# A change to a kernel

A Trainium2 kernel in raw Bass. Each change is traced through the code before it is run; then its result is given, and at the end why.

## The inputs

The reference program's inputs, by name, type and shape:

~~~text
L0_attn_x: float32 [2, 1024, 128]
L0_attn_Wg_w: float32 [128, 128]
L0_attn_Wg_b: float32 [128]
L0_attn_Wr_w: float32 [128, 128]
L0_attn_Wr_b: float32 [128]
L0_attn_Wk_w: float32 [128, 128]
L0_attn_Wk_b: float32 [128]
L0_attn_Wv_w: float32 [128, 128]
L0_attn_Wv_b: float32 [128]
L0_attn_Wo_w: float32 [128, 128]
L0_attn_Wo_b: float32 [128]
L0_attn_mg: float32 [128]
L0_attn_mr: float32 [128]
L0_attn_mk: float32 [128]
L0_attn_mv: float32 [128]
L0_attn_w: float32 [16, 8]
L0_attn_u: float32 [16, 8]
L0_ffn_Wqkv: float32 [6, 128, 3072]
L0_ffn_q_scale: float32 [6, 64]
L0_ffn_k_scale: float32 [6, 64]
L0_ffn_Wo: float32 [6, 1024, 128]
L0_ffn_ln_g: float32 [6, 128]
L0_ffn_ln_b: float32 [6, 128]
L0_ffn_W1: float32 [6, 128, 682]
L0_ffn_b1: float32 [6, 682]
L0_ffn_W2: float32 [6, 341, 128]
L0_ffn_b2: float32 [6, 128]
L0_c: float32 [2, 128]
L0_wmod: float32 [128, 768]
L1_attn_w_qkv: float32 [3072, 128]
L1_attn_w_out: float32 [128, 1024]
L1_attn_rel_bias: float32 [255, 16]
L1_ffn_gate_w: float32 [128, 8]
L1_ffn_w1: float32 [8, 128, 512]
L1_ffn_b1: float32 [8, 512]
L1_ffn_w2: float32 [8, 512, 128]
L1_ffn_b2: float32 [8, 128]
L1_c: float32 [2, 128]
L1_wmod: float32 [128, 768]
~~~

## The kernel

This version passes the check below. Parts that the changes do not touch are left out, as marked.

~~~python
from contextlib import ExitStack
import concourse.bass as bass
import concourse.mybir as mybir
F32 = mybir.dt.float32
BF16 = mybir.dt.bfloat16
F32R = mybir.dt.float32r
U32 = mybir.dt.uint32
ALU = mybir.AluOpType
ACT = mybir.ActivationFunctionType
AX = mybir.AxisListType
P = 128
B = 2
N = 1024
TOK = B * N
CH = 512
NCH = TOK // CH
PAD = 33
# ... lines 18 to 24 left out
SLOTS = TOK // BLK
INNER = HEADS * HD
FF = 341
FB = 3
FROWS = [128, 128, FF - 256]
EXPERTS = 8
EF = 512
EFB = EF // P
TB = TOK // P
LN_EPS = 1e-5
def build(nc, A, out):
    with ExitStack() as whole:
        def sb(name, shape, dt=F32, ctx=whole):
            return ctx.enter_context(nc.sbuf_tensor(name, shape, dt))
        def sem(name, ctx=whole):
            return ctx.enter_context(nc.semaphore(name))
        bank = whole.enter_context(nc.psum_tensor("bank", [P, 8, CH], F32))
        x_main = sb("x_main", [P, B, N])
        h_in = sb("h_in", [P, B, PAD + N])
        h_mid = sb("h_mid", [P, B, PAD + N])
        ident = sb("ident", [P, P])
        mean_w = sb("mean_w", [P, P])
        eps = sb("eps", [P, 1])
        mod = sb("mod", [P, 2, 6, B])
        gate_a = sb("gate_a", [P, 2, 2, B])
        def x_chunk(c):
            return x_main[:, c // 2, (c % 2) * CH:(c % 2 + 1) * CH]
# ... lines 52 to 57 left out
            s_in = sem("s_in")
# ... lines 59 to 64 left out
            def _(sp):
                sp.dma_start(c_t[:, :, :], A["c_t"]).then_inc(s_in, 16)
                sp.dma_start(wmod[:, :, :], A["wmod"]).then_inc(s_in, 16)
                sp.dma_start(x_main[:, :, :], A["x_t"]).then_inc(s_in, 16)
                sp.dma_start(ident[:, :], A["ident"]).then_inc(s_in, 16)
                sp.wait_ge(s_in, 64)
            @block.gpsimd
            def _(pool):
                pool.memset(mean_w[:, :], 1.0 / P).then_inc(s_const, 1)
                pool.memset(eps[:, :], LN_EPS).then_inc(s_const, 1)
                pool.memset(h_in[:, :, 0:PAD], 0.0).then_inc(s_const, 1)
                pool.memset(h_mid[:, :, 0:PAD], 0.0).then_inc(s_const, 1)
                pool.wait_ge(s_const, 4)
            @block.scalar
            def _(act):
                act.wait_ge(s_in, 64)
                act.activation(c_silu[:, :, :], c_t[:, :, :], ACT.Silu).then_inc(s_silu, 1)
            @block.tensor
            def _(pe):
                pe.wait_ge(s_silu, 1)
                for la in range(2):
                    for j in range(6):
                        mm = pe.matmul(bank[:, 0, (la * 6 + j) * B:(la * 6 + j + 1) * B],
                                       wmod[:, la, j * P:(j + 1) * P], c_silu[:, la, :], start=True, stop=True)
                mm.then_inc(s_mod_mm, 1)
# ... lines 90 to 120 left out
                S = type("S", (), first_sems)
# ... lines 122 to 124 left out
                    def _(pe):
                        for c in range(NCH):
                            pe.matmul(bank[:, c, :], mean_w[:, :], x_chunk(c), start=True, stop=True).then_inc(S.mean, 1)
                        for c in range(NCH):
                            pe.wait_ge(S.squared, c + 1)
                            pe.matmul(bank[:, 4 + c, :], mean_w[:, :], squares[:, c, :], start=True, stop=True)\
                              .then_inc(S.var, 1)
# ... lines 132 to 172 left out
        diff = sb("tm_diff", [P, 2, CH], ctx=ctx)
        mix = sb("tm_mix", [P, 2, 4, CH], ctx=ctx)
        gate = sb("tm_gate", [P, B, N], ctx=ctx)
# ... lines 176 to 178 left out
        acc = sb("tm_acc", [P, B, N], ctx=ctx)
        decay = sb("tm_decay", [P, 2], ctx=ctx)
        s_w = sem("s_tm_weights")
        s_wrap = sem("s_tm_wrap")
        s_diff = sem("s_tm_diff")
# ... lines 184 to 196 left out
        with nc.Block(no_gpsimd_drain=True) as block:
            @block.sync
            def _(sp):
                sp.dma_start(w[:, :, :], A["tm_w"]).then_inc(s_w, 16)
                sp.dma_start(vec[:, :], A["tm_vec"]).then_inc(s_w, 16)
                sp.dma_start(group_mean[:, :], A["group_mean"]).then_inc(s_w, 16)
                sp.wait_ge(s_w, 48)
# ... lines 204 to 246 left out
            def _(pe):
                pe.wait_ge(s_w, 48)
                for c in range(NCH):
                    if c >= 2:
                        pe.wait_ge(s_gate, c - 1)
                        pe.wait_ge(s_kv, c - 1)
                    for i in range(4):
                        pe.wait_ge(s_mix, 4 * c + i + 1)
                        pe.matmul(bank[:, 4 * (c % 2) + i, :], w[:, i, :], mix[:, c % 2, i, :],
                                  start=True, stop=True).then_inc(s_proj, 1)
# ... lines 257 to 272 left out
        with nc.Block(no_gpsimd_drain=True) as block:
# ... lines 274 to 302 left out
            def _(act):
                for c in range(NCH):
                    act.wait_ge(s_cen, c + 1)
                    act.activation(sq[:, c, :], at(recv, c), ACT.Square).then_inc(s_sq, 1)
                for c in range(NCH):
                    act.wait_ge(s_var, c + 1)
                    act.activation(dev[:, c, :], bank[:, 4 + c, :], ACT.Ln, bias=eps[:, :]).then_inc(s_ln, 1)
                for c in range(NCH):
                    act.wait_ge(s_ln, c + 1)
                    act.activation(dev[:, c, :], dev[:, c, :], ACT.Exp, scale=-0.5).then_inc(s_rstd, 1)
# ... lines 313 to 325 left out
    with nc.Block(no_gpsimd_drain=True) as block:
        @block.vector
        def _(dve):
            for c in range(NCH):
                dve.scalar_tensor_tensor(out=x_chunk(c), in0=src(c), scalar=mod[:, la, 5, c // 2:c // 2 + 1],
                                         in1=x_chunk(c), op0=ALU.mult, op1=ALU.add).then_inc(s_x, 1)
            dve.wait_ge(s_x, NCH)
def local_transformer(nc, A, sb, sem, bank, ident, mean_w, eps, h_in, h_mid, padded):
    ALL = LAYERS * SLOTS
    PAIR = 2 * BLK
    CHUNKS = ALL // 2
    BLOCKS = SLOTS // 2
    WCH = 6
    WS = 10
    with ExitStack() as ctx:
        def buf(name, shape, dt=F32):
            return sb(f"lt_{name}", shape, dt, ctx=ctx)
        w_high = buf("w_high", [P, WS, CH], F32R)
        w_low = buf("w_low", [P, WS, CH], F32R)
# ... lines 345 to 388 left out
        S = type("S", (), {n: sem(f"s_lt_{n}") for n in names})
        s_w = (S.w_even, S.w_odd)
# ... lines 391 to 404 left out
        def block(t, c, back=0, f=slice(0, P)):
# ... lines 406 to 481 left out
        with nc.Block(no_gpsimd_drain=True) as blk:
# ... lines 483 to 591 left out
                def split_low(k):
                    pool.wait_ge(S.w_high, k + 1)
                    pool.tensor_tensor(w_low[:, k % WS, :], w_raw[:, k % 2, :], w_high[:, k % WS, :].bitcast(F32),
                                       ALU.subtract).then_inc(S.w_low, 1)
# ... lines 596 to 770 left out
                def up(c, j):
                    r, m = c // BLOCKS % 2, FROWS[j]
                    if j == 0:
                        pe.wait_ge(S.f_normed, c + 1)
                    wait_free(pe, "up", c, j)
                    o = bank[0:m, turn_bank("up", c, j), :]
                    pe.matmul(o[:, 0:PAIR], w_1[:, r, FF + j * P:FF + j * P + m], f_norm[:, :], start=True, stop=True)
                    pe.matmul(o[:, PAIR:2 * PAIR], w_1[:, r, j * P:j * P + m], f_norm[:, :], start=True, stop=True)\
                      .then_inc(S.up, 1)
                def down(c):
                    pe.wait_ge(S.hidden, FB * (c + 1))
                    wait_free(pe, "down", c, 0)
                    for j in range(FB):
                        m = FROWS[j]
                        mm = pe.matmul(bank[:, turn_bank("down", c, 0), 0:PAIR], w_2[0:m, c // BLOCKS % 2, j, :],
                                       f_hid[0:m, j, :], start=j == 0, stop=j == FB - 1)
                    mm.then_inc(S.down, 1)
# ... lines 788 to 820 left out
                def split_high(k):
                    act.wait_ge(s_w[k % 2], 16 * (k // 2 + 1))
                    wait_place(act, k)
                    act.copy(w_high[:, k % WS, :], w_raw[:, k % 2, :]).then_inc(S.w_high, 1)
# ... lines 825 to 1012 left out
                    dve.scalar_tensor_tensor(out=f_hid[0:m, j, :], in0=bank[0:m, turn_bank("up", c, j), PAIR:2 * PAIR],
                                             scalar=lvec[0:m, c // BLOCKS % 2, 3 + j:4 + j], in1=f_gate[0:m, j, :],
                                             op0=ALU.add, op1=ALU.mult).then_inc(S.hidden, 1)
                def finish(c):
                    dve.wait_ge(S.down, c + 1)
                    if c % BLOCKS < BLOCKS - 1:
                        dve.wait_ge(s_x[(c + 1) % 2], 32 * ((c + 1) // 2 + 1))
                    dve.scalar_tensor_tensor(out=block(h_in, c),
                                             in0=bank[:, turn_bank("down", c, 0), 0:PAIR].rearrange("p (b t) -> p b t", b=B),
                                             scalar=lvec[:, c // BLOCKS % 2, 2:3], in1=block(h_mid, c),
                                             op0=ALU.add, op1=ALU.add).then_inc(S.ff_out, 1)
# ... lines 1024 to 1054 left out
def full_attention(nc, A, sb, sem, bank, ident, h_in, padded, x_chunk, mod):
# ... lines 1056 to 1059 left out
    UPQ = 4
    QUADS = UNITS // UPQ
    QPH = QB // UPQ
    KB = N // 32
    JW = 256
    JPH = 12
    SCALE = HD ** -0.5
    with ExitStack() as ctx:
        def buf(name, shape, dt=F32):
            return sb(f"fa_{name}", shape, dt, ctx=ctx)
# ... lines 1070 to 1096 left out
        S = type("S", (), sems)
        numbers = [s.num for s in sems.values()]
        s_w = (S.w_even, S.w_odd)
        s_wo = (S.wo_even, S.wo_odd)
        JOBS = ((1, 0), (1, 1), (1, 2), (1, 3), (0, 0), (0, 1), (2, 0), (2, 1), (2, 2), (2, 3), (0, 2), (0, 3))
# ... lines 1102 to 1152 left out
        with nc.Block(no_gpsimd_drain=True) as block:
# ... lines 1154 to 1228 left out
                def add(n):
                    pool.wait_ge(S.y, n + 1)
                    c = n // 2 % NCH
                    if n >= 2 * NCH:
                        pool.wait_ge(S.x, n - 2 * NCH + 1)
                    x = x_chunk(c)[:, n % 2 * JW:n % 2 * JW + JW]
                    pool.tensor_tensor(x, x, y[:, n % 2, :], ALU.add).then_inc(S.x, 1)
# ... lines 1236 to 1253 left out
            def _(pe):
# ... lines 1255 to 1272 left out
                def scores(u):
# ... lines 1274 to 1280 left out
                    for part in range(2):
# ... lines 1282 to 1285 left out
                        for n, (ql, kl) in enumerate(((qk_high, qk_high), (qk_high, qk_low), (qk_low, qk_high))):
                            for par in range(2):
                                f = slice(HD * par, HD * par + HD)
                                mm = pe.matmul(bank[:, 2 * par + part, :], ql[f, 0, b, q], kl[f, 1, b, k],
                                               start=n == 0, stop=n == 2 and not near)
                        if near:
# ... lines 1292 to 1295 left out
                            for n, r in enumerate((rel_high, rel_low)):
                                for par in range(2):
                                    mm = pe.matmul(bank[:, 2 * par, 0:P * (qb - 5)], anti[:, :], r[:, par, cols],
                                                   start=False, stop=n == 1)
                    mm.then_inc(S.scores, 1)
                def weigh_v(q, s):
# ... lines 1302 to 1306 left out
                    for kb in range(KB // UPQ * s, KB // UPQ * (s + 1)):
                        for a in range(4):
                            rows = slice(32 * a, 32 * a + 32)
                            for par in range(2):
                                d = slice(HD * par, HD * par + HD)
                                mm = pe.matmul(bank[d, 4 + a, 0:P].rearrange("p (u r) -> p u r", u=UPQ),
# ... lines 1313 to 1316 left out
                def spread_inverse(q):
# ... lines 1318 to 1320 left out
                    for a in range(4):
                        rows = slice(32 * a, 32 * a + 32)
                        for par in range(2):
                            d = slice(HD * par, HD * par + HD)
                            mm = pe.matmul(bank[d, 4 + a, P:2 * P].rearrange("p (u r) -> p u r", u=UPQ), mean_32[rows, :],
# ... lines 1326 to 1358 left out
            def _(act):
# ... lines 1360 to 1362 left out
                def empty_job(j):
                    half, i = j // JPH, j % JPH
                    part = JOBS[i][1]
                    if half == 0:
                        act.wait_ge(S.proj, j + 1)
                    if i in LOWS:
                        n = lows_done(half, LOWS.index(i))
                        if n >= 4:
                            act.wait_ge(S.low, n - 3)
                        act.copy(raw[:, n % 4, :], job_bank(j)).then_inc(S.raw, 1)
# ... lines 1373 to 1377 left out
                def round_job(j):
                    half, i = j // JPH, j % JPH
                    kind, part = JOBS[i]
                    if i in LOWS:
                        n = lows_done(half, LOWS.index(i))
                        act.wait_ge(S.raw, n + 1)
                        act.copy(qk_high[:, kind, half % 2, JW * part:JW * part + JW], raw[:, n % 4, :]).then_inc(S.high, 1)
                def exponent(u):
# ... lines 1386 to 1390 left out
                    if u >= 2:
                        act.wait_ge(S.turned, 2 * (u - 2) + 1)
                    act.activation(prob[:, u % 2, 0, :], bank[:, 0:2, :].rearrange("p a n -> p (a n)"), ACT.Exp,
                                   bias=neg_max[:, u % 2, 0:1], accum_out=sums[:, 0:1]).then_inc(S.probs, 1)
                    act.wait_ge(S.negmax, 2 * u + 2)
                    if u >= 2:
                        act.wait_ge(S.turned, 2 * (u - 2) + 2)
                    for part in range(2):
                        act.activation(prob[:, u % 2, 1, CH * part:CH * part + CH], bank[:, 2 + part, :], ACT.Exp,
                                       bias=neg_max[:, u % 2, 1:2], accum_out=sums[:, 1 + part:2 + part]).then_inc(S.probs, 1)
                def empty_out(n):
# ... lines 1402 to 1404 left out
                    act.activation(y[:, n % 2, :], out_bank(n), ACT.Copy, scale=mod[:, 1, 2, b:b + 1])\
                       .then_inc(S.y, 1)
                def empty_inverse(q):
                    if q >= 1:
                        act.wait_ge(S.att_t, q)
                    act.copy(inv_all[:, :, :], bank[:, 4:8, P:2 * P]).then_inc(S.inv_out, 1)
                def empty_att(q):
                    if q >= 1:
                        act.wait_ge(S.att_t, q)
                    act.copy(att[:, :, :], bank[:, 4:8, 0:P]).then_inc(S.att, 1)
                def round_rel(p):
# ... lines 1416 to 1418 left out
                    act.copy(rel_high[:, :, :], rel[:, :, :]).then_inc(S.rel_high, 1)
# ... lines 1420 to 1427 left out
                for u in STEPS:
# ... lines 1429 to 1441 left out
                    if u == 2:
                        act.wait_ge(S.load, 16)
                        act.copy(anti[:, :], anti_in[:, :]).then_inc(S.anti, 1)
# ... lines 1445 to 1449 left out
            def _(dve):
                def ready_rel(p):
                    dve.wait_ge(S.rel_in, 16 * (p + 1))
                    for par in range(2):
                        dve.tensor_scalar(rel[:, par, 0:2 * P - 1], rel[:, par, 0:2 * P - 1], rel[:, par, 2 * P - 1:2 * P],
                                          None, ALU.subtract).then_inc(S.rel, 1)
# ... lines 1456 to 1466 left out
                def turn(u):
# ... lines 1468 to 1470 left out
                    for par in range(2):
                        dve.wait_ge(S.probs, 3 * u + 1 + 2 * par)
                        dve.transpose(prob_t[:, q % 2, par, u % UPQ, :], prob[:, u % 2, par, :]).then_inc(S.turned, 1)
                def invert(q):
                    r = row_sum[:, q % 2, :, :]
                    dve.wait_ge(S.probs, 3 * UPQ * (q + 1))
                    dve.tensor_tensor(r[:, :, 1:2], r[:, :, 1:2], r[:, :, 2:3], ALU.add).then_inc(S.sums, 1)
# ... lines 1478 to 1480 left out
                    dve.reciprocal(inv_sum[:, :, :].rearrange("p a u -> p u a"), r[:, :, 0:2]).then_inc(S.inv, 1)
# ... lines 1482 to 1488 left out
                maximum(0)
                for u in STEPS:
                    s, q = u % UPQ, weighed_at(u)
                    if u + 1 < UNITS:
                        maximum(u + 1)
                    if u < UNITS:
                        turn(u)
                    if q is not None:
                        if s == 0:
                            invert(q)
                        elif s == 1:
                            turn_inverse(q)
                    if u % PER == 2 and 1 <= u // PER < PAIRS:
# ... lines 1502 to 1512 stand in the diff
        top_i = buf("top_i", [P, TB, 8], U32)
        top_f = buf("top_f", [P, TB, 8])
# ... lines 1515 to 1780 stand in the diff
    half = np.arange(0, HD, 2, dtype=f)
    inv_freq = (f(1.0) / np.power(f(10000.0), half / f(HD))).astype(f)
    t = np.arange(N, dtype=f)
    freqs = t[:, None] * inv_freq[None, :]
    base = (half + f(0.4 * HD)) / f(1.4 * HD)
    power = (t - f(N // 2)) / f(WIN // 2)
    scale = np.power(base[None, :], power[:, None]).astype(f)
    qk = np.stack([scale * f(8.0), f(1.0) / scale], 1)
    cos = np.cos(freqs)[:, None, :] * qk
    sin = np.sin(freqs)[:, None, :] * qk
    cos = np.concatenate([cos, cos], -1).astype(f)
    sin = np.concatenate([-sin, sin], -1).astype(f)
    def blocks(a):
        return np.ascontiguousarray(a.reshape(N // P, P, 2 * HD).transpose(1, 0, 2))
# ... lines 1795 to 1801 left out
    return {
        "cos": blocks(cos), "sin": blocks(sin), "mask": mask, "ident": eye,
        "anti": np.ascontiguousarray(eye[::-1]),
        "group_mean": np.kron(np.eye(P // 8, dtype=f), np.full((8, 8), 0.125, f)).astype(f),
        "iota": np.tile(np.arange(EXPERTS, dtype=f), (P, 1)),
    }
def _layout(d):
# ... lines 1809 to 1814 left out
    L = d
# ... lines 1816 to 1819 left out
    b1 = L["L0_ffn_b1"]
    w2 = np.zeros((LAYERS, P, FB, P), np.float32)
    for j in range(FB):
        m = FROWS[j]
        lv[:, 0:m, 3 + j] = b1[:, j * P:j * P + m]
        lv[:, 0:m, 6 + j] = b1[:, FF + j * P:FF + j * P + m]
        w2[:, 0:m, j, :] = L["L0_ffn_W2"][:, j * P:j * P + m, :]
# ... lines 1827 to 1830 left out
    return {
# ... lines 1832 to 1840 left out
        "lt_w1": c(L["L0_ffn_W1"]), "lt_w2": w2, "lt_vec": lv,
# ... lines 1842 to 1844 left out
        "gate_w": c(L["L1_ffn_gate_w"]), "ex_b2": c(L["L1_ffn_b2"]),
        "ex_w1": again(L["L1_ffn_w1"]),
        "ex_w2": again(L["L1_ffn_w2"].reshape(EXPERTS, EFB, P, P).transpose(0, 2, 1, 3)),
        "ex_b1": again(L["L1_ffn_b1"].reshape(EXPERTS, EFB, P).transpose(0, 2, 1)),
    }
def kernel(**inputs):
# ... lines 1851 to 1857 left out
    for name, a in host.items():
        arrays[f"in_{name}_dram"] = _np.ascontiguousarray(a)
        aps[name] = nc.dram_tensor(f"in_{name}_dram", a.shape, _mybir.dt.from_np(a.dtype), kind="ExternalInput").ap()
    o = nc.dram_tensor("out_0_dram", (B, N, P), F32, kind="ExternalOutput").ap()
# ... lines 1862 to 1864 left out
~~~

## The check

Each version is built for the chip and then run in the instruction-level simulator with its race detector on. The run must end, and the outputs must be finite and agree with the reference within bounds. A version can fail by a data race, a semaphore race, a deadlock, NaN or inf, wrong values, a read of memory that it has not written, or a refusal by the build. The simulator fills memory that was never written with NaN and refuses most reads of bytes that still belong to an earlier tile.

## Change 1, to the kernel above

~~~diff
--- before.py
+++ after.py
@@ -1502,11 +1502,13 @@
                         ready_rel(u // PER)
         nc.all_engine_barrier(sems_to_clear=range(min(numbers), max(numbers) + 1))
 def experts(nc, A, sb, sem, bank, ident, h_in, x_main, mod, out):
+    CHUNKS = EXPERTS * NCH
     with ExitStack() as ctx:
         def buf(name, shape, dt=F32):
             return sb(f"ex_{name}", shape, dt, ctx=ctx)
         gate_w = buf("gate_w", [P, EXPERTS])
-        b2 = buf("b2", [EXPERTS, P])
+        b2_rows = buf("b2_rows", [EXPERTS, P])
+        b2 = buf("b2", [P, EXPERTS])
         iota = buf("iota", [P, EXPERTS])
         logits = buf("logits", [P, TB, EXPERTS])
         top = buf("top", [P, TB, 8])
@@ -1515,266 +1517,278 @@
         pick = buf("pick", [P, 2, TB, EXPERTS])
         wt = buf("wt", [P, 4, TB])
         cw = buf("cw", [P, TB, EXPERTS])
-        cw_t = buf("cw_t", [EXPERTS, TB, P])
-        gb_diag = buf("gb_diag", [P, B, P])
-        gb_all = buf("gb_all", [P, B, P])
-        ones = buf("ones", [P, P])
-        acc = buf("acc", [P, TB, P])
+        cw_t = buf("cw_t", [EXPERTS, TOK])
+        cw_all = buf("cw_all", [P, 2, NCH, CH])
+        cw_kept = nc.dram_tensor("cw_kept", (EXPERTS, TOK), F32, kind="Internal").ap()
         w1 = buf("w1", [P, 2, EF])
         w1_high = buf("w1_high", [P, 2, EF], F32R)
         w1_low = buf("w1_low", [P, 2, EF], F32R)
-        h_high = buf("h_high", [P, B, N], F32R)
-        h_low = buf("h_low", [P, B, N], F32R)
         w2 = buf("w2", [P, 2, EFB, P])
+        w2_high = buf("w2_high", [P, 2, EFB, P], F32R)
+        w2_low = buf("w2_low", [P, 2, EFB, P], F32R)
         b1 = buf("b1", [P, 2, EFB])
-        cw_e = buf("cw_e", [P, 2, TB])
+        h_high = buf("h_high", [P, NCH, CH], F32R)
+        h_low = buf("h_low", [P, NCH, CH], F32R)
         hid = buf("hid", [P, 2, EFB, CH])
-        y = buf("y", [P, TB, P])
-        s_in = sem("s_ex_in")
-        s_w = sem("s_ex_first")
-        s_ones = sem("s_ex_ones")
-        s_lg = sem("s_ex_logits")
-        s_lo = sem("s_ex_logits_out")
-        s_top = sem("s_ex_top")
-        s_idx = sem("s_ex_index")
-        s_idf = sem("s_ex_index_f")
-        s_diff = sem("s_ex_diff")
-        s_exp = sem("s_ex_exp")
-        s_wt = sem("s_ex_wt")
-        s_cw = sem("s_ex_cw")
-        s_ct = sem("s_ex_cwt")
-        s_cto = sem("s_ex_cwt_out")
-        s_b2 = sem("s_ex_b2")
-        s_b2o = sem("s_ex_b2_out")
-        s_gb = sem("s_ex_gb")
-        s_gbm = sem("s_ex_gb_mm")
-        s_gbo = sem("s_ex_gb_out")
-        s_high = sem("s_ex_first_high")
-        s_low = sem("s_ex_first_low")
-        def split_high(act, k, done):
-            act.copy(w1_high[:, k, :], w1[:, k, :]).then_inc(done, 1)
-        def split_low(pool, k, done):
-            pool.tensor_tensor(w1_low[:, k, :], w1[:, k, :], w1_high[:, k, :].bitcast(F32), ALU.subtract).then_inc(done, 1)
-        def h_block(t):
-            lo = PAD + (t % (TB // B)) * P
-            return h_in[:, t // (TB // B), lo:lo + P]
+        hid_high = buf("hid_high", [P, 2, EFB, CH], F32R)
+        hid_low = buf("hid_low", [P, 2, EFB, CH], F32R)
+        part = buf("part", [P, 2, CH])
+        acc = buf("acc", [P, NCH, CH])
+        y = buf("y", [P, 2, 4, P])
+        names = ("gate b2 b2_turned b2_out iota w1_even w1_odd w2_even w2_odd b1_even b1_odd h_high h_low w_high w_low logits logits_out top index "
+                 "index_f diff exp wt pick cw cw_turned cw_t cw_kept cw_even cw_odd up gelu hid_high hid_low down part added done turned "
+                 "y out").split()
+        S = type("S", (), {n: sem(f"s_ex_{n}") for n in names})
+        s_w1 = (S.w1_even, S.w1_odd)
+        s_w2 = (S.w2_even, S.w2_odd)
+        s_b1 = (S.b1_even, S.b1_odd)
+        s_cw = (S.cw_even, S.cw_odd)
+        UP, DOWN = (0, 1, 2, 3), (4, 5)
+        def h_chunk(c):
+            return h_in[:, c // 2, PAD + (c % 2) * CH:PAD + (c % 2) * CH + CH]
+        def x_chunk(c):
+            return x_main[:, c // 2, (c % 2) * CH:(c % 2) * CH + CH]
         with nc.Block(no_gpsimd_drain=True) as block:
             @block.sync
             def _(sp):
-                sp.dma_start(gate_w[:, :], A["gate_w"]).then_inc(s_in, 16)
-                sp.dma_start(b2[:, :], A["ex_b2"]).then_inc(s_in, 16)
-                sp.dma_start(iota[:, :], A["iota"]).then_inc(s_in, 16)
-                sp.dma_start(w1[:, 0, :], A["ex_w1"][0]).then_inc(s_w, 16)
-                sp.dma_start(w2[:, 0, :, :], A["ex_w2"][0]).then_inc(s_w, 16)
-                sp.dma_start(b1[:, 0, :], A["ex_b1"][0]).then_inc(s_w, 16)
-                sp.wait_ge(s_in, 48)
-                sp.wait_ge(s_w, 48)
+                def load_expert(e):
+                    r = e % 2
+                    if e >= 2:
+                        sp.wait_ge(S.w_low, 2 * (e - 1))
+                        sp.wait_ge(S.gelu, EFB * NCH * (e - 1))
+                    sp.dma_start(w1[:, r, :], A["ex_w1"][e]).then_inc(s_w1[r], 16)
+                    sp.dma_start(b1[:, r, :], A["ex_b1"][e]).then_inc(s_b1[r], 16)
+                    sp.dma_start(w2[:, r, :, :], A["ex_w2"][e]).then_inc(s_w2[r], 16)
+                def spread_weights(e):
+                    if e >= 2:
+                        sp.wait_ge(S.part, NCH * (e - 1))
+                    sp.dma_start(cw_all[:, e % 2, :, :].rearrange("p c n -> p (c n)"),
+                                 cw_kept[e:e + 1, :].to_broadcast([P, TOK])).then_inc(s_cw[e % 2], 16)
+                sp.dma_start(gate_w[:, :], A["gate_w"]).then_inc(S.gate, 16)
+                load_expert(0)
+                sp.dma_start(iota[:, :], A["iota"]).then_inc(S.iota, 16)
+                sp.dma_start(b2_rows[:, :], A["ex_b2"]).then_inc(S.b2, 16)
+                load_expert(1)
+                sp.wait_ge(S.cw_t, NCH)
+                sp.dma_start(cw_kept, cw_t[:, :]).then_inc(S.cw_kept, 16)
+                sp.wait_ge(S.cw_kept, 16)
+                spread_weights(0)
+                spread_weights(1)
+                for e in range(2, EXPERTS):
+                    load_expert(e)
+                    spread_weights(e)
+                rows = out.rearrange("b (t p) d -> p (b t) d", p=P)
+                for c in range(NCH):
+                    sp.wait_ge(S.y, c + 1)
+                    sp.dma_start(rows[:, 4 * c:4 * c + 4, :], y[:, c % 2, :, :]).then_inc(S.out, 16)
+                for r in range(2):
+                    for s in (s_w1, s_w2, s_b1, s_cw):
+                        sp.wait_ge(s[r], 16 * EXPERTS // 2)
+                for s in (S.gate, S.b2, S.iota):
+                    sp.wait_ge(s, 16)
+                sp.wait_ge(S.out, 16 * NCH)
             @block.gpsimd
             def _(pool):
-                pool.memset(ones[:, :], 1.0).then_inc(s_ones, 1)
-                pool.wait_ge(s_ones, 1)
-                for b in range(B):
-                    pool.wait_ge(s_high, b + 1)
-                    pool.tensor_tensor(h_low[:, b, :], h_in[:, b, PAD:PAD + N], h_high[:, b, :].bitcast(F32), ALU.subtract)\
-                        .then_inc(s_low, 1)
-                pool.wait_ge(s_high, 3)
-                split_low(pool, 0, s_low)
-                pool.wait_ge(s_low, 3)
+                def split_low(e):
+                    r = e % 2
+                    pool.wait_ge(S.w_high, 2 * e + 1)
+                    pool.tensor_tensor(w1_low[:, r, :], w1[:, r, :], w1_high[:, r, :].bitcast(F32), ALU.subtract)\
+                        .then_inc(S.w_low, 1)
+                    pool.wait_ge(S.w_high, 2 * e + 2)
+                    pool.tensor_tensor(w2_low[:, r, :, :], w2[:, r, :, :], w2_high[:, r, :, :].bitcast(F32), ALU.subtract)\
+                        .then_inc(S.w_low, 1)
+                def add(n):
+                    e, c = n // NCH, n % NCH
+                    pool.wait_ge(S.part, n + 1)
+                    if e >= 2:
+                        pool.wait_ge(S.added, n - 2 * NCH + 1)
+                    pool.tensor_tensor(acc[:, c, :], acc[:, c, :], part[:, n % 2, :], ALU.add).then_inc(S.added, 1)
+                split_low(0)
+                split_low(1)
+                for n in range(NCH, CHUNKS):
+                    if n % NCH == 0 and n // NCH + 1 < EXPERTS:
+                        split_low(n // NCH + 1)
+                    add(n)
             @block.tensor
             def _(pe):
-                pe.wait_ge(s_in, 48)
+                def up(n):
+                    e, c = n // NCH, n % NCH
+                    if c == 0:
+                        pe.wait_ge(S.w_low, 2 * e + 1)
+                    if e == 0:
+                        pe.wait_ge(S.h_low, c + 1)
+                    for j in range(EFB):
+                        if n >= 1:
+                            pe.wait_ge(S.gelu, EFB * (n - 1) + j + 1)
+                        o, col = bank[:, UP[j], :], slice(j * P, (j + 1) * P)
+                        pe.matmul(o, w1_high[:, e % 2, col], h_high[:, c, :], start=True, stop=False)
+                        pe.matmul(o, w1_high[:, e % 2, col], h_low[:, c, :], start=False, stop=False)
+                        pe.matmul(o, w1_low[:, e % 2, col], h_high[:, c, :], start=False, stop=True).then_inc(S.up, 1)
+                def down(n):
+                    e = n // NCH
+                    if n % NCH == 0:
+                        pe.wait_ge(S.w_low, 2 * e + 2)
+                    if n >= 2:
+                        pe.wait_ge(S.part, n - 1)
+                    o = bank[:, DOWN[n % 2], :]
+                    for j in range(EFB):
+                        pe.wait_ge(S.hid_high, EFB * n + j + 1)
+                        pe.matmul(o, w2_high[:, e % 2, j, :], hid_high[:, n % 2, j, :], start=j == 0, stop=False)
+                        pe.matmul(o, w2_low[:, e % 2, j, :], hid_high[:, n % 2, j, :], start=False, stop=False)
+                        pe.wait_ge(S.hid_low, EFB * n + j + 1)
+                        mm = pe.matmul(o, w2_high[:, e % 2, j, :], hid_low[:, n % 2, j, :], start=False, stop=j == EFB - 1)
+                    mm.then_inc(S.down, 1)
+                def turn_weights():
+                    pe.wait_ge(S.cw, 1)
+                    pe.wait_ge(S.b2_out, 1)
+                    for c in range(NCH):
+                        if c >= 2:
+                            pe.wait_ge(S.cw_t, c - 1)
+                        for i in range(4):
+                            mm = pe.transpose(bank[0:EXPERTS, 6 + c % 2, i * P:(i + 1) * P], cw[:, 4 * c + i, :], ident[:, :])
+                        mm.then_inc(S.cw_turned, 1)
+                def turn_out(c):
+                    pe.wait_ge(S.done, c + 1)
+                    if c >= 2:
+                        pe.wait_ge(S.y, c - 1)
+                    for i in range(4):
+                        mm = pe.transpose(bank[:, 6 + c % 2, i * P:(i + 1) * P], acc[:, c, i * P:(i + 1) * P], ident[:, :])
+                    mm.then_inc(S.turned, 1)
+                pe.wait_ge(S.gate, 16)
                 for t in range(TB):
-                    mm = pe.matmul(bank[:, 0, t * EXPERTS:(t + 1) * EXPERTS], h_block(t), gate_w[:, :], start=True, stop=True)
-                mm.then_inc(s_lg, 1)
-                pe.wait_ge(s_ones, 1)
-                pe.wait_ge(s_gb, 2)
-                for b in range(B):
-                    mm = pe.matmul(bank[:, 1, b * P:(b + 1) * P], ones[:, :], gb_diag[:, b, :], start=True, stop=True)
-                mm.then_inc(s_gbm, 1)
-                pe.wait_ge(s_cw, 3)
-                for g in range(4):
-                    for i in range(4):
-                        mm = pe.transpose(bank[0:EXPERTS, 2 + g % 2, i * P:(i + 1) * P], cw[:, 4 * g + i, :], ident[:, :])
-                    mm.then_inc(s_ct, 1)
-                    if g >= 1:
-                        pe.wait_ge(s_cto, g)
-                for g in range(4):
-                    pe.wait_ge(s_cto, g + 1)
-                    for i in range(4):
-                        mm = pe.matmul(bank[:, 4 + g, i * P:(i + 1) * P], cw_t[:, 4 * g + i, :], b2[:, :], start=True, stop=True)
-                    mm.then_inc(s_b2, 1)
+                    mm = pe.matmul(bank[:, 6, t * EXPERTS:(t + 1) * EXPERTS], h_chunk(t // 4)[:, t % 4 * P:t % 4 * P + P],
+                                   gate_w[:, :], start=True, stop=True)
+                mm.then_inc(S.logits, 1)
+                pe.wait_ge(S.b2, 16)
+                pe.transpose(bank[:, 6, TB * EXPERTS:(TB + 1) * EXPERTS], b2_rows[:, :], ident[0:EXPERTS, 0:EXPERTS])\
+                  .then_inc(S.b2_turned, 1)
+                up(0)
+                for n in range(CHUNKS):
+                    if n + 1 < CHUNKS:
+                        up(n + 1)
+                    if n == 0:
+                        turn_weights()
+                    down(n)
+                    if n == CHUNKS - 1:
+                        for c in range(NCH):
+                            turn_out(c)
             @block.scalar
             def _(act):
-                for b in range(B):
-                    act.copy(h_high[:, b, :], h_in[:, b, PAD:PAD + N]).then_inc(s_high, 1)
-                act.wait_ge(s_w, 48)
-                split_high(act, 0, s_high)
-                act.wait_ge(s_diff, 1)
-                act.activation(wt[:, 1, :], wt[:, 0, :], ACT.Exp).then_inc(s_exp, 1)
+                def split_high(e):
+                    r = e % 2
+                    act.wait_ge(s_w1[r], 16 * (e // 2 + 1))
+                    if e >= 2:
+                        act.wait_ge(S.up, EFB * NCH * (e - 1))
+                    act.copy(w1_high[:, r, :], w1[:, r, :]).then_inc(S.w_high, 1)
+                    act.wait_ge(s_w2[r], 16 * (e // 2 + 1))
+                    if e >= 2:
+                        act.wait_ge(S.down, NCH * (e - 1))
+                    act.copy(w2_high[:, r, :, :], w2[:, r, :, :]).then_inc(S.w_high, 1)
+                def gelu(n):
+                    e, c = n // NCH, n % NCH
+                    if c == 0:
+                        act.wait_ge(s_b1[e % 2], 16 * (e // 2 + 1))
+                    for j in range(EFB):
+                        act.wait_ge(S.up, EFB * n + j + 1)
+                        if n >= 2:
+                            act.wait_ge(S.hid_low, EFB * (n - 2) + j + 1)
+                        act.activation(hid[:, n % 2, j, :], bank[:, UP[j], :], ACT.Gelu, bias=b1[:, e % 2, j:j + 1])\
+                           .then_inc(S.gelu, 1)
+                def empty_turned(c):
+                    act.wait_ge(S.turned, c + 1)
+                    if c >= 2:
+                        act.wait_ge(S.out, 16 * (c - 1))
+                    act.copy(y[:, c % 2, :, :].rearrange("p t d -> p (t d)"), bank[:, 6 + c % 2, :]).then_inc(S.y, 1)
+                act.copy(h_high[:, 0, :], h_chunk(0)).then_inc(S.h_high, 1)
+                split_high(0)
+                for c in range(1, NCH):
+                    act.copy(h_high[:, c, :], h_chunk(c)).then_inc(S.h_high, 1)
+                act.wait_ge(S.diff, 1)
+                act.activation(wt[:, 1, :], wt[:, 0, :], ACT.Exp).then_inc(S.exp, 1)
+                for n in range(CHUNKS):
+                    gelu(n)
+                    if n == 1:
+                        for c in range(NCH):
+                            act.wait_ge(S.cw_turned, c + 1)
+                            act.copy(cw_t[:, c * CH:(c + 1) * CH], bank[0:EXPERTS, 6 + c % 2, :]).then_inc(S.cw_t, 1)
+                        split_high(1)
+                    elif n % NCH == 1 and n // NCH + 1 < EXPERTS:
+                        split_high(n // NCH + 1)
+                for c in range(NCH):
+                    empty_turned(c)
             @block.vector
             def _(dve):
-                for b in range(B):
-                    dve.tensor_scalar(gb_diag[:, b, :], ident[:, :], mod[:, 1, 5, b:b + 1], None, ALU.mult).then_inc(s_gb, 1)
-                dve.wait_ge(s_lg, 1)
-                dve.tensor_copy(logits[:, :, :].rearrange("p t e -> p (t e)"), bank[:, 0, 0:TB * EXPERTS]).then_inc(s_lo, 1)
-                dve.wait_ge(s_lo, 1)
-                for t in range(TB):
-                    dve.max(top[:, t, :], logits[:, t, :]).then_inc(s_top, 1)
-                dve.wait_ge(s_top, TB)
-                for t in range(TB):
-                    dve.max_index(top_i[:, t, :], top[:, t, :], logits[:, t, :]).then_inc(s_idx, 1)
-                dve.tensor_tensor(wt[:, 0, :], top[:, :, 1], top[:, :, 0], ALU.subtract).then_inc(s_diff, 1)
-                dve.wait_ge(s_idx, TB)
-                dve.tensor_copy(top_f[:, :, :], top_i[:, :, :]).then_inc(s_idf, 1)
-                dve.wait_ge(s_idf, 1)
-                dve.wait_ge(s_in, 48)
-                for k in range(2):
-                    dve.tensor_tensor(pick[:, k, :, :], top_f[:, :, k:k + 1].to_broadcast([P, TB, EXPERTS]),
-                                      iota[:, :].unsqueeze(1).to_broadcast([P, TB, EXPERTS]), ALU.is_equal).then_inc(s_idf, 1)
-                dve.wait_ge(s_exp, 1)
-                dve.tensor_scalar(wt[:, 2, :], wt[:, 1, :], 1.0, None, ALU.add).then_inc(s_wt, 1)
-                dve.wait_ge(s_wt, 1)
-                dve.reciprocal(wt[:, 2, :], wt[:, 2, :]).then_inc(s_wt, 1)
-                dve.wait_ge(s_wt, 2)
-                dve.tensor_tensor(wt[:, 3, :], wt[:, 1, :], wt[:, 2, :], ALU.mult).then_inc(s_wt, 1)
-                dve.wait_ge(s_wt, 3)
-                dve.wait_ge(s_idf, 3)
-                for k in range(2):
-                    dve.tensor_tensor(pick[:, k, :, :], pick[:, k, :, :],
-                                      wt[:, 2 + k, :].unsqueeze(2).to_broadcast([P, TB, EXPERTS]), ALU.mult).then_inc(s_cw, 1)
-                dve.wait_ge(s_cw, 2)
-                dve.tensor_tensor(cw[:, :, :], pick[:, 0, :, :], pick[:, 1, :, :], ALU.add).then_inc(s_cw, 1)
-                dve.wait_ge(s_gbm, 1)
-                dve.tensor_copy(gb_all[:, :, :].rearrange("p b d -> p (b d)"), bank[:, 1, 0:B * P]).then_inc(s_gbo, 1)
-                for g in range(4):
-                    dve.wait_ge(s_ct, g + 1)
-                    dve.tensor_copy(cw_t[:, 4 * g:4 * g + 4, :].rearrange("e t n -> e (t n)"), bank[0:EXPERTS, 2 + g % 2, :])\
-                       .then_inc(s_cto, 1)
-                for g in range(4):
-                    dve.wait_ge(s_b2, g + 1)
-                    dve.tensor_copy(acc[:, 4 * g:4 * g + 4, :].rearrange("p t d -> p (t d)"), bank[:, 4 + g, :]).then_inc(s_b2o, 1)
-                dve.wait_ge(s_b2o, 4)
-                dve.wait_ge(s_gbo, 1)
-        names = "odd next high low cw_e up gelu down added".split()
-        first = {n: sem(f"s_ex_{n}", ctx) for n in names}
-        S = type("S", (), first)
-        numbers = [s.num for s in first.values()]
-        span = range(min(numbers), max(numbers) + 1)
-        def chunk(t, c):
-            return t[:, c // 2, (c % 2) * CH:(c % 2 + 1) * CH]
-        with nc.Fori(0, EXPERTS // 2) as two:
-            e = 2 * two
-            with nc.Block(no_gpsimd_drain=True) as block:
-                @block.sync
-                def _(sp):
-                    sp.dma_start(w1[:, 1, :], A["ex_w1"][e + 1]).then_inc(S.odd, 16)
-                    sp.dma_start(w2[:, 1, :, :], A["ex_w2"][e + 1]).then_inc(S.odd, 16)
-                    sp.dma_start(b1[:, 1, :], A["ex_b1"][e + 1]).then_inc(S.odd, 16)
-                    sp.wait_ge(S.odd, 48)
-                    sp.wait_ge(S.down, NCH)
-                    sp.dma_start(w1[:, 0, :], A["ex_w1"][e + 2]).then_inc(S.next, 16)
-                    sp.dma_start(w2[:, 0, :, :], A["ex_w2"][e + 2]).then_inc(S.next, 16)
-                    sp.dma_start(b1[:, 0, :], A["ex_b1"][e + 2]).then_inc(S.next, 16)
-                    sp.wait_ge(S.next, 48)
-                @block.gpsimd
-                def _(pool):
-                    for i, k in enumerate((1, 0)):
-                        pool.wait_ge(S.high, i + 1)
-                        split_low(pool, k, S.low)
-                    pool.wait_ge(S.low, 2)
-                @block.tensor
-                def _(pe):
-                    def up(n):
-                        k, c = n // NCH, n % NCH
-                        if n == NCH:
-                            pe.wait_ge(S.odd, 48)
-                            pe.wait_ge(S.low, 1)
-                        for j in range(EFB):
-                            if n >= 1:
-                                pe.wait_ge(S.gelu, EFB * (n - 1) + j + 1)
-                            col = slice(j * P, (j + 1) * P)
-                            pe.matmul(bank[:, j, :], w1_high[:, k, col], chunk(h_high, c), start=True, stop=False)
-                            pe.matmul(bank[:, j, :], w1_high[:, k, col], chunk(h_low, c), start=False, stop=False)
-                            pe.matmul(bank[:, j, :], w1_low[:, k, col], chunk(h_high, c), start=False, stop=True)\
-                              .then_inc(S.up, 1)
-                    def down(n):
-                        k, c = n // NCH, n % NCH
-                        pe.wait_ge(S.gelu, EFB * (n + 1))
-                        if n >= 2:
-                            pe.wait_ge(S.added, 4 * (n - 1))
-                        for t in range(4):
-                            for j in range(EFB):
-                                mm = pe.matmul(bank[:, 4 + n % 2, t * P:(t + 1) * P], hid[:, n % 2, j, t * P:(t + 1) * P],
-                                               w2[:, k, j, :], start=j == 0, stop=j == EFB - 1)
-                        mm.then_inc(S.down, 1)
-                    for n in range(2 * NCH):
-                        up(n)
-                        if n >= 1:
-                            down(n - 1)
-                    down(2 * NCH - 1)
-                @block.scalar
-                def _(act):
-                    for n in range(2 * NCH):
-                        if n == NCH:
-                            act.wait_ge(S.odd, 48)
-                        for j in range(EFB):
-                            act.wait_ge(S.up, EFB * n + j + 1)
-                            if n >= 2 and j == 0:
-                                act.wait_ge(S.down, n - 1)
-                            act.activation(hid[:, n % 2, j, :], bank[:, j, :], ACT.Gelu, bias=b1[:, n // NCH, j:j + 1])\
-                               .then_inc(S.gelu, 1)
-                        if n == 1:
-                            act.wait_ge(S.odd, 48)
-                            split_high(act, 1, S.high)
-                        elif n == 2 * NCH - 2:
-                            act.wait_ge(S.next, 48)
-                            split_high(act, 0, S.high)
-                @block.vector
-                def _(dve):
+                def route():
+                    dve.wait_ge(S.logits, 1)
+                    dve.tensor_copy(logits[:, :, :].rearrange("p t e -> p (t e)"), bank[:, 6, 0:TB * EXPERTS])\
+                       .then_inc(S.logits_out, 1)
+                    dve.wait_ge(S.b2_turned, 1)
+                    dve.tensor_copy(b2[:, :], bank[:, 6, TB * EXPERTS:(TB + 1) * EXPERTS]).then_inc(S.b2_out, 1)
+                    dve.wait_ge(S.logits_out, 1)
+                    for t in range(TB):
+                        dve.max(top[:, t, :], logits[:, t, :]).then_inc(S.top, 1)
+                    dve.wait_ge(S.top, TB)
+                    dve.tensor_tensor(wt[:, 0, :], top[:, :, 1], top[:, :, 0], ALU.subtract).then_inc(S.diff, 1)
+                    for t in range(TB):
+                        dve.max_index(top_i[:, t, :], top[:, t, :], logits[:, t, :]).then_inc(S.index, 1)
+                    dve.wait_ge(S.index, TB)
+                    dve.tensor_copy(top_f[:, :, :], top_i[:, :, :]).then_inc(S.index_f, 1)
+                    dve.wait_ge(S.exp, 1)
+                    dve.tensor_scalar(wt[:, 2, :], wt[:, 1, :], 1.0, None, ALU.add).then_inc(S.wt, 1)
+                    dve.wait_ge(S.wt, 1)
+                    dve.reciprocal(wt[:, 2, :], wt[:, 2, :]).then_inc(S.wt, 1)
+                    dve.wait_ge(S.wt, 2)
+                    dve.tensor_tensor(wt[:, 3, :], wt[:, 1, :], wt[:, 2, :], ALU.mult).then_inc(S.wt, 1)
+                    dve.wait_ge(S.index_f, 1)
+                    dve.wait_ge(S.iota, 16)
                     for k in range(2):
-                        dve.tensor_copy(cw_e[:, k, :], cw[:, :, e + k]).then_inc(S.cw_e, 1)
-                    dve.wait_ge(S.cw_e, 2)
-                    for n in range(2 * NCH):
-                        k, c = n // NCH, n % NCH
-                        dve.wait_ge(S.down, n + 1)
-                        if n == NCH:
-                            dve.wait_ge(S.added, 4 * NCH)
-                        for t in range(4):
-                            a = acc[:, 4 * c + t, :]
-                            dve.scalar_tensor_tensor(out=a, in0=bank[:, 4 + n % 2, t * P:(t + 1) * P],
-                                                     scalar=cw_e[:, k, 4 * c + t:4 * c + t + 1], in1=a,
-                                                     op0=ALU.mult, op1=ALU.add).then_inc(S.added, 1)
-                    dve.wait_ge(S.added, 8 * NCH)
-            nc.all_engine_barrier(sems_to_clear=span)
-        s_xt = sem("s_ex_x_turned")
-        s_gy = sem("s_ex_gated")
-        s_y = sem("s_ex_y")
-        s_out = sem("s_ex_out")
-        rows = out.rearrange("b (t p) d -> p (b t) d", p=P)
-        with nc.Block() as block:
-            @block.tensor
-            def _(pe):
-                for g in range(4):
-                    for i in range(4):
-                        t = 4 * g + i
-                        mm = pe.transpose(bank[:, g, i * P:(i + 1) * P],
-                                          x_main[:, t // 8, (t % 8) * P:(t % 8 + 1) * P], ident[:, :])
-                    mm.then_inc(s_xt, 1)
-            @block.vector
-            def _(dve):
-                for g in range(4):
-                    o = y[:, 4 * g:4 * g + 4, :]
-                    dve.tensor_tensor(o, acc[:, 4 * g:4 * g + 4, :], gb_all[:, g // 2:g // 2 + 1, :].to_broadcast([P, 4, P]),
-                                      ALU.mult).then_inc(s_gy, 1)
-                    dve.wait_ge(s_gy, g + 1)
-                    dve.wait_ge(s_xt, g + 1)
-                    dve.tensor_tensor(o, o, bank[:, g, :].rearrange("p (t d) -> p t d", d=P), ALU.add).then_inc(s_y, 1)
-            @block.sync
-            def _(sp):
-                for g in range(4):
-                    sp.wait_ge(s_y, g + 1)
-                    sp.dma_start(rows[:, 4 * g:4 * g + 4, :], y[:, 4 * g:4 * g + 4, :]).then_inc(s_out, 16)
-                sp.wait_ge(s_out, 64)
+                        dve.tensor_tensor(pick[:, k, :, :], top_f[:, :, k:k + 1].to_broadcast([P, TB, EXPERTS]),
+                                          iota[:, :].unsqueeze(1).to_broadcast([P, TB, EXPERTS]), ALU.is_equal)\
+                           .then_inc(S.pick, 1)
+                    dve.wait_ge(S.wt, 3)
+                    dve.wait_ge(S.pick, 2)
+                    for k in range(2):
+                        dve.tensor_tensor(pick[:, k, :, :], pick[:, k, :, :],
+                                          wt[:, 2 + k, :].unsqueeze(2).to_broadcast([P, TB, EXPERTS]), ALU.mult)\
+                           .then_inc(S.pick, 1)
+                    dve.wait_ge(S.pick, 4)
+                    dve.tensor_tensor(cw[:, :, :], pick[:, 0, :, :], pick[:, 1, :, :], ALU.add).then_inc(S.cw, 1)
+                def split_hidden(n):
+                    for j in range(EFB):
+                        dve.wait_ge(S.gelu, EFB * n + j + 1)
+                        if n >= 2 and j == 0:
+                            dve.wait_ge(S.down, n - 1)
+                        dve.tensor_copy(hid_high[:, n % 2, j, :], hid[:, n % 2, j, :]).then_inc(S.hid_high, 1)
+                        dve.wait_ge(S.hid_high, EFB * n + j + 1)
+                        dve.tensor_tensor(hid_low[:, n % 2, j, :], hid[:, n % 2, j, :], hid_high[:, n % 2, j, :].bitcast(F32),
+                                          ALU.subtract).then_inc(S.hid_low, 1)
+                def weigh(n):
+                    e, c = n // NCH, n % NCH
+                    if c == 0:
+                        dve.wait_ge(s_cw[e % 2], 16 * (e // 2 + 1))
+                    if n == 0:
+                        dve.wait_ge(S.b2_out, 1)
+                    if e >= 1 and n >= NCH + 2:
+                        dve.wait_ge(S.added, n - NCH - 1)
+                    dve.wait_ge(S.down, n + 1)
+                    dve.scalar_tensor_tensor(out=acc[:, c, :] if e == 0 else part[:, n % 2, :], in0=bank[:, DOWN[n % 2], :],
+                                             scalar=b2[:, e:e + 1], in1=cw_all[:, e % 2, c, :], op0=ALU.add, op1=ALU.mult)\
+                       .then_inc(S.part, 1)
+                def finish(c):
+                    dve.wait_ge(S.added, CHUNKS - 2 * NCH + c + 1)
+                    dve.scalar_tensor_tensor(out=acc[:, c, :], in0=acc[:, c, :], scalar=mod[:, 1, 5, c // 2:c // 2 + 1],
+                                             in1=x_chunk(c), op0=ALU.mult, op1=ALU.add).then_inc(S.done, 1)
+                for c in range(NCH):
+                    dve.wait_ge(S.h_high, c + 1)
+                    dve.tensor_tensor(h_low[:, c, :], h_chunk(c), h_high[:, c, :].bitcast(F32), ALU.subtract).then_inc(S.h_low, 1)
+                route()
+                split_hidden(0)
+                for n in range(CHUNKS):
+                    if n + 1 < CHUNKS:
+                        split_hidden(n + 1)
+                    weigh(n)
+                for c in range(NCH):
+                    finish(c)
 def _constants():
     import numpy as np
     f = np.float32
~~~

### Trace

1. The diff, in order.
   - `b2` is renamed `b2_rows` [8,128], and a new `b2` is [128,8].
   - `cw_t` becomes [8,TOK]. `cw_all`, the DRAM tensor `cw_kept`, the `w2` and `hid` high/low parts and `part` are new; `acc` is [P,NCH,CH] and `y` is [P,2,4,P].
   - The semaphores become 41 names, some in even/odd pairs.
   - SP now loads all experts, spreads `cw_kept`, and stores `y`.
   - Pool does the low weights and `acc` additions.
   - PE uses banks 0-3 for up, 4-5 for down, and 6-7 for logits, `b2`, `cw` and output turns.
   - ACT rounds, runs Gelu and evacuates turns. DVE routes, splits `hid`, weighs and finishes.
   - The Fori loop, its barrier and the final block go.

2. Space. The new large buffers are `w1` and `w2` with their parts 24576, `h` parts 16384, `hid` with parts 49152, `cw_t` 8192, `cw_all` 16384, `part` 4096, `acc` 8192 and `y` 4096 bytes, 131072 in all. `x_main`, `h_in` and `h_mid` add about 25 KB. This is far below 208 KiB.

3. Weight loads. For e=2 SP waits `w_low >= 2` and `gelu >= 16`. Both low parts of expert 0 are then done, their high parts before them, and `b1[:,0]` has been read sixteen times. `w1_even` therefore has one DMA in flight; `split_high(2)` waits 32. For e=7 the waits are 12 and 96, the counts of expert 5. Rewriting `w1_high` at e=2 waits `up >= 16`; `w2_high` waits `down >= 4`. Pool writes the low parts after `w_high`, so it inherits those waits. This place closes.

4. Can the start deadlock? ACT rounds h chunk 0 and expert 0, then the other chunks, and waits `diff`. PE computes logits without ACT, and DVE reaches `diff` after h_low and top. ACT gives `exp`, then `gelu(0)` meets `up(0)`, which needs `w_low >= 1` and `h_low >= 1`. PE does `up(1)` after `gelu(0)`, then `turn_weights` waits `cw` and `b2_out`, both from `route`. ACT finishes `gelu(1)` and empties the four turns; at c=2 PE waits `cw_t >= 1`. SP sees `cw_t >= 4`, stores, waits 16 and spreads. DVE does `split_hidden(1)` before `weigh(0)`. Nothing waits in a circle.

5. Middle trip n=5. `split_high(2)` waits `down >= 4`; `up(5)`, already needed by `gelu(5)`, stands after `down(3)` on PE. The e=2 load needs `gelu >= 16`, already passed. `spread_weights(2)` needs `part >= 4` and is needed only at `weigh(8)`. Last trip n=31: PE skips `up(32)`, does `down(31)`, then turns. The loop ends.

6. `part` and `acc`. `weigh(6)` waits `added >= 1`, which is add(4), the last user of `part[:,0]`. `weigh(31)` waits 26, which is add(29). `add(8)` waits `added >= 1`, add(4) on the same chunk. `finish(c)` waits 25+c, exactly add(28+c). The first writes of `acc` are `weigh(0..3)`, ordered by `part`. All reads find written data.

7. `hid`. `gelu(2)` waits `hid_low >= j+1`; `split_hidden(2)` waits `down >= 1`; `down(2)` waits `part >= 1` for bank 4. For n=31 the values are `down >= 30` and `part >= 30`. The DVE read after its own `hid_high` write has a semaphore wait. The fp32 sums run with three products per block, and the start flag is only at j=0 on the bank. Values hold: (down + b2) * cw is the routed output, then the gate and x.

8. Bank 6 at the start. PE ends logits in columns 0:128 with `.then_inc(S.logits, 1)`, then waits only `S.b2` and transposes `b2_rows` into columns 128:136. DVE, after `S.logits`, reads columns 0:128 of the same bank. Does anything order these two? `logits_out` is not waited by PE. The Trainium skill's PSUM page says TensorE writing and VectorE reading one bank and quadrant together is a collision, disjoint columns included. Nothing orders them. Whether they overlap depends on when the `b2_rows` DMA, queued behind expert 0 and iota, lands and on when DVE reaches the copy. The fault is real but possible, not certain; the bytes are disjoint.

9. Later use of banks 6-7. `turn_weights` writes bank 6 after `b2_out` and `cw`. `turn_out(0)` comes after all gelus, hence after the `cw_t` copies on ACT. `turn_out(2)` waits `y >= 1`. These close.

10. Output stores. SP for each c waits `y >= c+1` and issues a DMA with `.then_inc(S.out, 16)`; there is no wait on `S.out` between stores. ACT at c=2 waits `S.out >= 16` before overwriting `y[:,0]`. Which stores can be in flight? `y=1` releases store 0. ACT then copies c=1 without any `out` wait, `y=2` releases store 1, and both add to `S.out`. Sixteen can be ten engine completions from store 0 and six from store 1. The Trainium skill's DMA page says just this: two DMAs in flight on one semaphore let a wait pass before the earlier has landed, and one queue does not order their completion. At c=3 the wait for 32 can be met partly by store 2. No other line makes ACT wait for store 0.

11. Other DMA semaphores, for contrast. `w1`, `w2`, `b1` and `cw` alternate even/odd, and each reuse follows a consumer of the earlier load. `gate`, `b2`, `iota` and `cw_kept` carry one DMA each. The closing `S.out >= 64` needs all four stores. Only the intermediate waits on `S.out` are ambiguous.

12. Operands. Pool touches SBUF only. PSUM writes are by PE. The `b2_rows` transpose uses `ident[0:8, 0:8]` and gives [128,8]. `cw_kept` is stored and waited before the broadcast read. No refusal shows.

13. Weighing. The `S.out` wait is ambiguous on every schedule in which stores 0 and 1 are issued before the wait, and no line prevents that. The bank 6 pair would be met earlier, but it needs an overlap in time or a check by bank rather than by bytes. The forecast is a semaphore race on `S.out`, with the bank 6 conflict as the nearest rival.

Verdict before the run: it fails with a semaphore race (chance of passing: 8 in 100).

### Result

The version failed with a data race.

~~~text
PsumBankConflict: PSUM bank conflict (core 0): DVE READ(bank) and the earlier PE WRITE(bank) both use PSUM bank 6, partitions 0-31, and nothing orders them: the earlier instruction is PE instruction #29097 and engine DVE is only synchronized with PE instructions through #29096.
Prior Instruction I-51679 :  PE Matmult wait:S[s_ex_b2]>=16 out=[dt.float32@bank_set+3200:[[4096, 128], [1, 8]]] in=[dt.float32@ident_set:[[128, 8], [1, 8]], dt.float32@ex_b2_rows_set:[[128, 8], [1, 128]]] start_tensor_calc=True stop_tensor_calc=True is_transpose=True tile_size=(32, 128) tile_position=(0, 0)  update:S[s_ex_b2_turned]++1
Current Instruction I-53385 : DVE TensorCopy wait:S[s_ex_logits]>=1 out=[dt.float32@ex_logits_set:[[128, 128], [1, 128]]] in=[dt.float32@bank_set+3072:[[4096, 128], [1, 128]]]  update:S[s_ex_logits_out]++1
~~~

## Trying a fix

Step 8 found this: the `s_ex_b2` transpose, PE #29097, writes bank 6 while the DVE logits copy, synchronized only through #29096, reads it. The transpose has to wait for `logits_out`. Step 10's overlapping stores on `S.out` need one semaphore per parity.

~~~diff
--- before.py
+++ after.py
@@ -1538,5 +1538,5 @@
         names = ("gate b2 b2_turned b2_out iota w1_even w1_odd w2_even w2_odd b1_even b1_odd h_high h_low w_high w_low logits logits_out top index "
                  "index_f diff exp wt pick cw cw_turned cw_t cw_kept cw_even cw_odd up gelu hid_high hid_low down part added done turned "
-                 "y out").split()
+                 "y out_even out_odd").split()
         S = type("S", (), {n: sem(f"s_ex_{n}") for n in names})
         s_w1 = (S.w1_even, S.w1_odd)
@@ -1544,4 +1544,5 @@
         s_b1 = (S.b1_even, S.b1_odd)
         s_cw = (S.cw_even, S.cw_odd)
+        s_out = (S.out_even, S.out_odd)
         UP, DOWN = (0, 1, 2, 3), (4, 5)
         def h_chunk(c):
@@ -1581,5 +1582,5 @@
                 for c in range(NCH):
                     sp.wait_ge(S.y, c + 1)
-                    sp.dma_start(rows[:, 4 * c:4 * c + 4, :], y[:, c % 2, :, :]).then_inc(S.out, 16)
+                    sp.dma_start(rows[:, 4 * c:4 * c + 4, :], y[:, c % 2, :, :]).then_inc(s_out[c % 2], 16)
                 for r in range(2):
                     for s in (s_w1, s_w2, s_b1, s_cw):
@@ -1587,5 +1588,6 @@
                 for s in (S.gate, S.b2, S.iota):
                     sp.wait_ge(s, 16)
-                sp.wait_ge(S.out, 16 * NCH)
+                for s in s_out:
+                    sp.wait_ge(s, 16 * NCH // 2)
             @block.gpsimd
             def _(pool):
@@ -1661,4 +1663,5 @@
                 mm.then_inc(S.logits, 1)
                 pe.wait_ge(S.b2, 16)
+                pe.wait_ge(S.logits_out, 1)
                 pe.transpose(bank[:, 6, TB * EXPERTS:(TB + 1) * EXPERTS], b2_rows[:, :], ident[0:EXPERTS, 0:EXPERTS])\
                   .then_inc(S.b2_turned, 1)
@@ -1698,5 +1701,5 @@
                     act.wait_ge(S.turned, c + 1)
                     if c >= 2:
-                        act.wait_ge(S.out, 16 * (c - 1))
+                        act.wait_ge(s_out[c % 2], 16 * (c // 2))
                     act.copy(y[:, c % 2, :, :].rearrange("p t d -> p (t d)"), bank[:, 6 + c % 2, :]).then_inc(S.y, 1)
                 act.copy(h_high[:, 0, :], h_chunk(0)).then_inc(S.h_high, 1)
~~~

DVE raises `logits_out` after waiting only for `logits`, so the new PE wait closes no circle, and `b2_out` already guards the next write of bank 6. Stores 2 and 3 follow ACT's wait for 16 on their own parity, and each parity ends at 32. One more semaphore is needed; the total is not printed. The remaining risk is a later ordering fault or wrong values that the early stop hid. Chance of passing: 85 in 100.

The patched version passed the check.

The run confirms the bank 6 order and no deadlock; the patched version was not run on a chip. The wait cures the conflict, but PE reaches the transpose and `up(0)` only after the logits copy. The `S.out` split was not tested alone. The forecast's "after waiting only for `logits`" is false: DVE first passes `dve.wait_ge(S.h_high, c + 1)` four times; ACT raises that without PE, so no circle arises.

## Why change 1 failed

The deciding rule is in the Trainium skill's PSUM page: a TensorE write and a VectorE read of one bank and quadrant have to be ordered, whatever the columns. Before the change the logits had bank 0 to themselves and the gate product used bank 1, so the copy shared its bank with no later write in that block.

A run on a chip could go wrong: where the two overlap in time, the page reports error 1004 and wrong data in colliding reads. The overlap depends on when the `b2_rows` DMA lands; not run on a chip.

The trace in hindsight. Step 8 found the pair and its missing order, then called it "possible, not certain" because of the DMA's timing. Step 13 did name "a check by bank rather than by bytes", the rule that applied, but still ranked the pair second. The check counts accesses that nothing orders, a PSUM bank conflict among them, whether or not they overlap in time. The pair also stands near the beginning of `experts`, while the `S.out` waits come at its end, so the ranking should have been reversed.

The ambiguity in step 10 is sound: stores 0 and 1 can both be in flight on `S.out`, and the increments of store 1 are ordered neither after ACT's wait for 16 nor after those of store 0. The failing run stopped earlier, so that fault was never reported. The patched version gives each parity its own semaphore, and ACT's wait on it comes before the next store of that parity.

To carry over. When a change puts accesses of two different engines among TensorE, VectorE and ScalarE in one PSUM bank and quadrant, even in different columns, look for a wait that orders the two. If none exists, rank the conflict as a fault of order, without discounting it for timing.
